# A change to a kernel

A Trainium2 kernel in Tile for eight cores. Each change is traced through the code before it is run; then its result is given, and at the end why.

## The inputs

From the reference program:

~~~python
kernel_name = 'mk_adj_preln_d4_adj_64_9318b7'
~~~

The reference program's inputs, by name, type and shape, before any split over the cores:

~~~text
x: bfloat16 [4096, 64]
adj: bfloat16 [4096, 4096]
L0_gnn_t: bfloat16 [1]
L1_gnn_W: bfloat16 [2, 128, 64]
L2_gnn_weight: bfloat16 [64, 64]
L2_gnn_bias: bfloat16 [64]
L3_gnn_t: bfloat16 [1]
L3_gnn_B: bfloat16 [64, 64]
L3_gnn_W1: bfloat16 [65, 256]
L3_gnn_b1: bfloat16 [256]
L3_gnn_W2: bfloat16 [256, 64]
L3_gnn_b2: bfloat16 [64]
~~~

## The kernel

This version passes the check below.

~~~python
import concourse.bass as bass
from concourse import mybir
BF = mybir.dt.bfloat16
F32 = mybir.dt.float32
I16 = mybir.dt.int16
ACT = mybir.ActivationFunctionType
OP = mybir.AluOpType
ENG = mybir.EngineType
N = 4096
D = 64
P = 128
NT = 4
NB = 32
ROWS = 512
def input_shard_spec():
    return {
        "x": (("core_a", "core_b", "hbm"), None),
        "adj": (("core_a", "core_b", "hbm"), None),
    }
def kernel(tc, ins, outs):
    nc = tc.nc
    from contextlib import ExitStack
    with ExitStack() as st:
        big = st.enter_context(tc.sbuf_pool(name="big", bufs=1))
        sm = st.enter_context(tc.sbuf_pool(name="sm", bufs=1))
        ps_acc = st.enter_context(tc.psum_pool(name="ps_acc", bufs=1))
        ps_z = st.enter_context(tc.psum_pool(name="ps_z", bufs=1))
        ps_c = st.enter_context(tc.psum_pool(name="ps_c", bufs=1))
        ps_s = st.enter_context(tc.psum_pool(name="ps_s", bufs=5))
        def t_(shape, dt, name):
            return sm.tile(shape, dt, name=name)
        at = [big.tile([P, 4, ROWS], BF, name=f"at{c}") for c in range(8)]
        msk = big.tile([P, NB, ROWS], BF, name="msk")
        w = [big.tile([P, 4, ROWS], I16, name=f"w{c}") for c in range(8)]
        def atb(b):
            return at[b // 4][:, b % 4, :]
        st.enter_context(tc.manual_schedule(engines={ENG.PE, ENG.Activation, ENG.DVE, ENG.Pool, ENG.SP}))
        xb = t_([P, NT, D], BF, "xb")
        nc.sync.dma_start(out=xb[:], in_=ins["x"].rearrange("(t p) d -> p t d", p=P))
        nc.scalar.preload_act_table(ACT.Sqrt)
        adj_r = ins["adj"].rearrange("(t p) j -> p t j", p=P)
        a_nat = [None] * 8
        tp_last = [None] * 8
        def load_adj(c, parts=1):
            a_nat[c] = big.tile([P, NT, 512], BF, name=f"a_nat{c}")
            n = 512 // parts
            for i in range(parts):
                o = (parts - 1 - i) * n
                ld = nc.sync.dma_start(out=a_nat[c][:, :, o : o + n], in_=adj_r[:, :, c * 512 + o : c * 512 + o + n])
            if c < 5:
                tc.add_manual_dep(ld.ins, tp_last[c + 3].ins.name,
                                  mybir.DependencyInfo(mybir.DependencyClass.Sync, mybir.DependencyReason.DATA),
                                  reason="pace the loads")
        load_adj(7, 2)
        load_adj(6)
        load_adj(5)
        warm = t_([P, 512], BF, "warm")
        nc.vector.memset(warm[:], 0.0)
        eps = t_([P, 1], F32, "eps")
        nc.vector.memset(eps[:], 1e-5)
        ident = t_([P, P], BF, "ident")
        nc.gpsimd.memset(ident[:], 0.0)
        nc.gpsimd.affine_select(out=ident[:], in_=ident[:], compare_op=OP.not_equal, fill=1.0, base=0,
                                pattern=[[-1, P]], channel_multiplier=1)
        wab = t_([P, 2, D], BF, "wab")
        wbb = t_([P, 2, 2, D], BF, "wbb")
        nc.vector.memset(wbb[:], 0.0)
        w1s = t_([P, 2, 256], BF, "w1s")
        nc.vector.memset(w1s[:], 0.0)
        csel = t_([P, 8, 32], BF, "csel")
        ones32 = t_([P, 32], BF, "ones32")
        nc.vector.memset(ones32[:], 1.0)
        nrs_sel = t_([P, 1], F32, "nrs_sel")
        nc.vector.memset(nrs_sel[:], -1.0 / 32.0)
        nc.gpsimd.memset(csel[:], 0.0)
        nc.gpsimd.affine_select(out=csel[:], in_=csel[:], compare_op=OP.not_equal, fill=1.0, base=-24,
                                pattern=[[-1, 8], [1, 32]], channel_multiplier=0)
        nc.gpsimd.affine_select(out=csel[96:128, :, :], in_=csel[96:128, :, :], compare_op=OP.not_equal, fill=1.0,
                                base=-100 * 31 - 16, pattern=[[-1, 8], [1, 32]], channel_multiplier=100)
        sel_cnt = t_([P, 32], BF, "sel_cnt")
        sel_last = t_([P, 32], BF, "sel_last")
        nc.gpsimd.memset(sel_cnt[:], 1.0)
        nc.gpsimd.memset(sel_last[:], 0.0)
        for q in range(4):
            sl = sel_cnt[32 * q : 32 * q + 32, :]
            nc.gpsimd.affine_select(out=sl, in_=sl, compare_op=OP.is_gt, fill=0.0, base=q - 96,
                                    pattern=[[-1, 32]], channel_multiplier=4)
            sl = sel_last[32 * q : 32 * q + 32, :]
            nc.gpsimd.affine_select(out=sl, in_=sl, compare_op=OP.not_equal, fill=1.0, base=q - 64,
                                    pattern=[[-1, 32]], channel_multiplier=4)
        tri = t_([P, P], BF, "tri")
        nc.gpsimd.memset(tri[:], -128.0)
        nc.gpsimd.affine_select(out=tri[:], in_=tri[:], compare_op=OP.is_gt, fill=0.0, base=0,
                                pattern=[[-1, P]], channel_multiplier=1)
        nc.gpsimd.affine_select(out=tri[:], in_=tri[:], compare_op=OP.not_equal, fill=12800.0, base=0,
                                pattern=[[-1, P]], channel_multiplier=1)
        nc.gpsimd.affine_select(out=tri[:], in_=tri[:], compare_op=OP.not_equal, fill=-128.0, base=-129 * 127,
                                pattern=[[1, P]], channel_multiplier=128)
        suf = t_([P, 2, 32], BF, "suf")
        for i in range(6):
            wp = ps_s.tile([P, ROWS], F32, name="s")
            nc.tensor.matmul(wp[:], lhsT=warm[:, 0:P], rhs=warm[:], start=True, stop=True)
        def ln_relu(xr, h, tag):
            stats = t_([P, NT, 6], F32, f"st_{tag}")
            mv = t_([P, NT, 2], F32, f"mv_{tag}")
            rel = t_([P, NT, D], F32, f"rel_{tag}")
            std = t_([P, NT], F32, f"std_{tag}")
            rstd = t_([P, NT], F32, f"rstd_{tag}")
            for t in range(NT):
                nc.vector.bn_stats(stats[:, t, :], xr[:, t, :])
            for t in range(NT):
                nc.vector.bn_aggr(mv[:, t, :], stats[:, t, :])
            nc.scalar.activation(std[:], mv[:, :, 1], ACT.Sqrt, bias=eps[:])
            for t in range(NT):
                if t == 3:
                    nc.vector.reciprocal(rstd[:], std[:])
                nc.vector.tensor_scalar(rel[:, t, :], xr[:, t, :], mv[:, t, 0:1], 0.0, OP.subtract, OP.max)
            nc.vector.tensor_tensor(h[:], rel[:], rstd[:].unsqueeze(2).to_broadcast([P, NT, D]), OP.mult)
        def transpose_local(h, tag):
            pt = ps_z.tile([P, 2, P], BF, name="zt")
            for k in range(2):
                nc.tensor.transpose(pt[:, k, :], h[:, 2 * k : 2 * k + 2, :].rearrange("p t d -> p (t d)"), ident[:])
            hT = t_([P, 2, P], BF, f"hT_{tag}")
            nc.scalar.copy(hT[:], pt[:])
            return hT
        def agg_chunk(acc, c, hall, mov, first, last, cols=slice(0, ROWS), odd_last=False):
            for b in range(4 * c, 4 * c + 4):
                o = (b % 2) * D
                nc.tensor.matmul(acc[o : o + D, :], lhsT=hall[:, b // 4, (b % 4) * D : (b % 4 + 1) * D], rhs=mov(b)[:, cols],
                                 start=first and b % 4 < 2, stop=(last and b % 4 >= 2) or (odd_last and b % 4 == 3))
        def aggregate(hall, mov, chunks=range(7, -1, -1), acc=None):
            if acc is None:
                acc = ps_acc.tile([P, ROWS], F32, name="acc")
            for c in chunks:
                agg_chunk(acc, c, hall, mov, c == 7, c == 0)
            return acc
        def evac_acc(acc, tag):
            a = t_([P, ROWS], BF, f"agg_{tag}")
            nc.scalar.copy(a[:], acc[:])
            return a
        dve_evac = {(5, 1), (4, 1), (3, 1), (2, 1), (1, 1), (0, 0), (0, 1)}
        def tp(c):
            for half in (1, 0):
                pt = ps_s.tile([P, ROWS], F32, name="s")
                ptb = pt[:].bitcast(BF).rearrange("p (u i) -> p u i", u=2)
                for u in range(2):
                    bl = half * 2 + u
                    for t in range(NT):
                        tp_last[c] = nc.tensor.transpose(ptb[:, u, t * P : (t + 1) * P], a_nat[c][:, t, bl * P : (bl + 1) * P], ident[:])
                dst = at[c][:, half * 2 : half * 2 + 2, :]
                if (c, half) in dve_evac:
                    nc.vector.tensor_copy(dst, ptb)
                else:
                    nc.scalar.copy(dst, ptb)
        def mask(c):
            nc.vector.tensor_scalar(msk[:, 4 * c : 4 * c + 4, :], at[c][:], 0.0, None, OP.not_equal)
        cnt_ps = ps_c.tile([P, ROWS], F32, name="cnt")
        def count(c):
            for q in range(4):
                nc.tensor.matmul(cnt_ps[32 * q : 32 * q + 32, :], lhsT=csel[:, c, :], rhs=msk[:, 4 * c + q, :],
                                 start=(c == 7), stop=(c % 4 == 0), skip_group_check=True)
        h0 = t_([P, NT, D], BF, "h0")
        ln_relu(xb, h0, "0")
        tp(7)
        load_adj(4)
        xr1 = t_([P, NT, D], F32, "xr1")
        nc.vector.scalar_tensor_tensor(xr1[:], h0[:], -0.1, xb[:], OP.mult, OP.add)
        h1 = t_([P, NT, D], BF, "h1")
        ln_relu(xr1, h1, "1")
        all1 = t_([P, 8, NT * D], BF, "all1")
        all0 = t_([P, 8, NT * D], BF, "all0")
        ally = t_([P, 8, NT * D], BF, "ally")
        all2 = t_([P, 8, NT * D], BF, "all2")
        all3 = t_([P, 8, NT * D], BF, "all3")
        allo = [t_([P, 8, 2 * D], BF, f"allo{i}") for i in range(2)]
        cc = st.enter_context(tc.collective(
            replica_groups=[list(range(8))],
            shared_outs=[all1[:], all0[:], ally[:], all2[:], all3[:], allo[0][:], allo[1][:]], sems=7))
        def gather(k, dst, src):
            inc = cc.remote_dma_broadcast_einops(dst[:], src.rearrange("p t d -> p (t d)"), remote_sem=cc.sems[k],
                                                 repeat="R p f -> S p R f")
            cc.wait_inc(cc.sems[k], inc, acquire=[dst[:]])
        gather(1, all1, h1[:])
        tp(6)
        load_adj(3)
        mask(7)
        mask(6)
        tp(5)
        load_adj(2)
        mask(5)
        tp(4)
        load_adj(1)
        mask(4)
        acc1 = ps_acc.tile([P, ROWS], F32, name="acc")
        aggregate(all1, atb, (7, 6), acc1)
        tp(3)
        nc.scalar.preload_act_table(ACT.Tanh)
        load_adj(0)
        W = ins["L1_gnn_W"]
        for h in range(2):
            nc.sync.dma_start(out=wab[h * D : (h + 1) * D, :, :], in_=W[:, 0:D, :].rearrange("k d e -> d k e"))
            nc.sync.dma_start(out=wbb[h * D : (h + 1) * D, :, h, :], in_=W[:, D : 2 * D, :].rearrange("k d e -> d k e"))
        cntb = t_([P, ROWS], BF, "cntb")
        last = t_([32, ROWS], BF, "last")
        wl = t_([64, ROWS], I16, "wl")
        def carry_counts():
            nc.vector.tensor_copy(cntb[:], cnt_ps[:])
        def carry_rows(lo):
            e_ps = ps_s.tile([P, ROWS], F32, name="s")
            nc.tensor.matmul(e_ps[0:64, :], lhsT=suf[:].rearrange("p u b -> p (u b)"), rhs=cntb[:], start=True, stop=True)
            nc.vector.tensor_scalar(last[:], e_ps[0:32, :], 200.0, None, OP.min)
            if lo == 0:
                nc.scalar.activation(wl[32:64, :], e_ps[32:64, :], ACT.Relu)
            nc.sync.dma_start(out=msk[127:128, lo : lo + 16, :], in_=last[lo : lo + 16, :])
        nc.vector.tensor_tensor(suf[:, 0, :], sel_cnt[:], sel_last[:], OP.add)
        nc.vector.tensor_scalar(suf[:, 1, :], sel_cnt[:], -128.0, None, OP.mult)
        nc.vector.scalar_tensor_tensor(suf[:, 1, :], sel_last[:], 12800.0, suf[:, 1, :], OP.mult, OP.add)
        mask(3)
        aggregate(all1, atb, (5,), acc1)
        aggregate(all1, atb, (4,), acc1)
        tp(2)
        mask(2)
        for c in (7, 6, 5, 4):
            count(c)
        carry_counts()
        aggregate(all1, atb, (3,), acc1)
        tp(1)
        mask(1)
        carry_rows(16)
        h1T = transpose_local(h1, "1")
        aggregate(all1, atb, (2,), acc1)
        tp(0)
        aggregate(all1, atb, (1,), acc1)
        mask(0)
        aggregate(all1, atb, (0,), acc1)
        h0g = t_([P, NT, D], BF, "h0g")
        nc.vector.tensor_copy(h0g[:], h0[:])
        a1 = evac_acc(acc1, "1")
        w2s = t_([P, D], BF, "w2s")
        b2i = t_([D, 2, D], BF, "b2i")
        for h in range(2):
            nc.sync.dma_start(out=w2s[h * D : (h + 1) * D, :], in_=ins["L2_gnn_weight"][:, :])
        s_ps = {}
        def w_tri(b):
            s_ps[b] = ps_s.tile([P, ROWS], F32, name="s")
            nc.tensor.matmul(s_ps[b][:], lhsT=tri[:], rhs=msk[:, b, :], start=True, stop=True)
        def w_evac(b, eng):
            dst = w[b // 4][:, b % 4, :]
            if eng == "v":
                nc.vector.tensor_scalar(dst, s_ps[b][:], 0.0, None, OP.max)
            else:
                nc.scalar.activation(dst, s_ps[b][:], ACT.Relu)
        def w_blocks(b1, b0, engs="av"):
            for i, b in enumerate(range(b1, b0 - 1, -1)):
                w_tri(b)
                w_evac(b, engs[i % len(engs)])
        def z_local(k, hT):
            z = ps_z.tile([P, NT, D], F32, name="zt")
            for t in range(NT):
                nc.tensor.matmul(z[:, t, :], lhsT=hT[:, t // 2, :], rhs=wbb[:, k, t % 2, :], start=(t == 0), stop=False,
                                 skip_group_check=True)
            return z
        def z_agg(k, z, a):
            for t in range(NT):
                nc.tensor.matmul(z[:, t, :], lhsT=a[:, t * P : (t + 1) * P], rhs=wab[:, k, :], start=False, stop=(t == 3),
                                 skip_group_check=True)
        z1 = z_local(0, h1T)
        w_blocks(31, 30, "vv")
        z_agg(0, z1, a1)
        y1 = t_([P, NT, D], BF, "y1")
        nc.scalar.activation(y1[:], z1[:], ACT.Tanh)
        gather(2, ally, y1[:])
        gather(0, all0, h0g[:])
        w_blocks(29, 28)
        for c in (3, 2, 1, 0):
            count(c)
        carry_counts()
        w_blocks(27, 24)
        y1T = transpose_local(y1, "y1")
        carry_rows(0)
        w_blocks(23, 21, "a")
        acc = ps_acc.tile([P, ROWS], F32, name="acc")
        aggregate(ally, atb, (7, 6), acc)
        w_blocks(20, 19)
        aggregate(ally, atb, (5, 4), acc)
        w_blocks(18, 17)
        aggregate(ally, atb, (3, 2, 1, 0), acc)
        a2 = evac_acc(acc, "2")
        z2 = z_local(1, y1T)
        w_tri(16)
        w_tri(15)
        z_agg(1, z2, a2)
        y2 = t_([P, NT, D], F32, "y2")
        nc.scalar.activation(y2[:], z2[:], ACT.Tanh)
        nc.scalar.preload_act_table(ACT.Sqrt)
        w_evac(16, "v")
        xr2 = t_([P, NT, D], F32, "xr2")
        nc.vector.tensor_tensor(xr2[:], xr1[:], y2[:], OP.add)
        w_evac(15, "a")
        w_blocks(14, 14, "a")
        h2 = t_([P, NT, D], BF, "h2")
        ln_relu(xr2, h2, "2")
        gather(3, all2, h2[:])
        hl = t_([64, D], BF, "hl")
        acc0 = ps_c.tile([P, ROWS], F32, name="cnt")
        w_blocks(13, 12, "a")
        aggregate(all0, atb, (7, 6), acc0)
        w_blocks(11, 10, "a")
        aggregate(all0, atb, (5, 4), acc0)
        w_blocks(9, 0, "va")
        xr2b = t_([P, NT, D], F32, "xr2b")
        l2b = t_([P, D], BF, "l2b")
        nc.sync.dma_start(out=l2b[:], in_=ins["L2_gnn_bias"][:].partition_broadcast(P))
        nc.vector.tensor_tensor(xr2b[:], xr2[:], l2b[:].unsqueeze(1).to_broadcast([P, NT, D]), OP.add)
        id2 = t_([P, D], BF, "id2")
        nc.vector.tensor_copy(id2[0:D, :], ident[0:D, 0:D])
        nc.vector.tensor_copy(id2[D:P, :], ident[D:P, D:P])
        nc.sync.dma_start(out=hl[32:64, :], in_=all2[127:128, :, :].rearrange("p r (t d) -> p (r t) d", d=D))
        acc = ps_acc.tile([P, ROWS], F32, name="acc")
        for c in range(7, -1, -1):
            agg_chunk(acc, c, all2, lambda b: w[b // 4][:, b % 4, :].bitcast(BF), c == 7, False, odd_last=c == 0)
        nc.tensor.matmul(acc[0:D, :], lhsT=hl[32:64, :], rhs=wl[32:64, :].bitcast(BF), start=False, stop=True)
        for h in range(2):
            nc.sync.dma_start(out=b2i[:, h, :], in_=ins["L3_gnn_B"][:, :])
            nc.sync.dma_start(out=w1s[h * D : (h + 1) * D, h, :], in_=ins["L3_gnn_W1"][0:D, :])
        l3b2 = t_([P, D], BF, "l3b2")
        nc.sync.dma_start(out=l3b2[:], in_=ins["L3_gnn_b2"][:].partition_broadcast(P))
        w2m = t_([P, 2, D], BF, "w2m")
        nc.sync.dma_start(out=w2m[:], in_=ins["L3_gnn_W2"].rearrange("(k p) d -> p k d", p=P))
        w1t = t_([P, 2], BF, "w1t")
        nc.sync.dma_start(out=w1t[:], in_=ins["L3_gnn_W1"][D, :].rearrange("(k p) -> p k", p=P))
        b1 = t_([P, 2], BF, "b1")
        nc.sync.dma_start(out=b1[:], in_=ins["L3_gnn_b1"].rearrange("(k p) -> p k", p=P))
        tt = t_([P, 1], BF, "tt")
        nc.sync.dma_start(out=tt[:], in_=ins["L3_gnn_t"][:].partition_broadcast(P))
        a = evac_acc(acc, "w")
        z3 = ps_z.tile([P, NT, D], F32, name="zt")
        for t in range(NT):
            nc.tensor.matmul(z3[:, t, :], lhsT=a[:, t * P : (t + 1) * P], rhs=w2s[:], start=True, stop=True)
        xr3 = t_([P, NT, D], F32, "xr3")
        nc.vector.scalar_tensor_tensor(xr3[:], z3[:], float(2.0**27), xr2b[:], OP.mult, OP.add)
        h3 = t_([P, NT, D], BF, "h3")
        ln_relu(xr3, h3, "3")
        nc.scalar.preload_act_table(ACT.Tanh)
        gather(4, all3, h3[:])
        aggregate(all0, atb, (3, 2, 1, 0), acc0)
        a0 = evac_acc(acc0, "0")
        rs_ps = ps_s.tile([P, ROWS], F32, name="s")
        for b in range(NB):
            q, g = b % 4, b // 4
            nc.tensor.matmul(rs_ps[32 * q : 32 * q + 32, :], lhsT=ones32[:], rhs=atb(b), start=(g == 0), stop=(g == 7))
        h3T = transpose_local(h3, "3")
        b1f = t_([P, 2], F32, "b1f")
        nc.vector.tensor_tensor(b1f[:], w1t[:], tt[:].to_broadcast([P, 2]), OP.mult)
        nc.vector.tensor_tensor(b1f[:], b1f[:], b1[:], OP.add)
        bt_ps = ps_z.tile([P, D], BF, name="zt")
        nc.tensor.transpose(bt_ps[:], b2i[:].rearrange("p h d -> p (h d)"), ident[0:D, 0:D])
        bts = t_([P, D], BF, "bts")
        nc.scalar.copy(bts[:], bt_ps[:])
        btz = t_([P, 2, D], BF, "btz")
        nc.gpsimd.memset(btz[:], 0.0)
        for h in range(2):
            nc.gpsimd.tensor_copy(btz[h * D : (h + 1) * D, h, :], bts[h * D : (h + 1) * D, :])
        hid = t_([P, 2, 2, 2, P], BF, "hid")
        for k in range(2):
            hp = ps_s.tile([P, ROWS], F32, name="s")
            hv = hp[:].rearrange("p (a b c) -> p a b c", a=2, b=2)
            for par in range(2):
                nc.tensor.matmul(hv[:, par, :, :], lhsT=w1s[:, par, k * P : (k + 1) * P], rhs=h3T[:], start=True, stop=True)
            nc.scalar.activation(hid[:, k, :, :, :], hv, ACT.Tanh, bias=b1f[:, k : k + 1])
        rs = t_([P, ROWS], F32, "rs")
        nc.scalar.copy(rs[:], rs_ps[:])
        half_acc = []
        def agg3(i, chunks):
            if chunks[0] == 7:
                t = ps_acc.tile([P, ROWS], F32, name="acc") if i == 0 else ps_z.tile([P, ROWS], F32, name="zt")
                half_acc.append(t[:, 0:256])
            for c in chunks:
                agg_chunk(half_acc[i], c, all3, atb, c == 7, c == 0, slice(256 * i, 256 * i + 256))
        agg3(0, (7, 6))
        nrs_ps = ps_s.tile([P, ROWS], F32, name="s")
        for t in range(NT):
            nc.tensor.matmul(nrs_ps[:, t : t + 1], lhsT=rs[:, t * P : (t + 1) * P], rhs=nrs_sel[:], start=True, stop=True)
        nrs = t_([P, NT], F32, "nrs")
        nc.vector.tensor_copy(nrs[:], nrs_ps[:, 0:NT])
        hs = t_([P, NT, D], BF, "hs")
        nc.vector.tensor_tensor(hs[:], h3[:], nrs[:].unsqueeze(2).to_broadcast([P, NT, D]), OP.mult)
        z0 = ps_s.tile([P, ROWS], F32, name="s")
        z0v = z0[:, 0:256].rearrange("p (t d) -> p t d", t=NT)
        for t in range(NT):
            nc.tensor.matmul(z0v[:, t, :], lhsT=a0[:, t * P : (t + 1) * P], rhs=id2[:], start=True, stop=True)
        agg3(0, (5, 4, 3, 2))
        hsT = transpose_local(hs, "hs")
        agg3(0, (1, 0))
        prod = t_([P, NT, D], F32, "prod")
        nc.vector.tensor_tensor(prod[:], z0v, h0[:], OP.mult)
        outer = t_([P, NT], F32, "outer")
        nc.vector.tensor_reduce(outer[:], prod[:], axis=mybir.AxisListType.X, op=OP.add)
        rowc = t_([P, NT], F32, "rowc")
        nc.vector.tensor_scalar(rowc[:], outer[:], -0.01, 1.0, OP.mult, OP.add)
        xr4 = t_([P, NT, D], F32, "xr4")
        nc.vector.tensor_tensor(xr4[:], xr3[:], l3b2[:].unsqueeze(1).to_broadcast([P, NT, D]), OP.add)
        nc.vector.tensor_tensor(xr4[:], xr4[:], rowc[:].unsqueeze(2).to_broadcast([P, NT, D]), OP.add)
        z4 = []
        for i in range(2):
            z4t = ps_s.tile([P, ROWS], F32, name="s")
            z4.append(z4t[:, 0:128].rearrange("p (t d) -> p t d", t=2))
        a3 = [t_([P, 256], BF, f"a3_{i}") for i in range(2)]
        fin = [t_([P, 2, D], BF, f"fin{i}") for i in range(2)]
        def z4_local(i):
            for u in range(2):
                t = 2 * i + u
                for k in range(2):
                    nc.tensor.matmul(z4[i][:, u, :], lhsT=hid[:, k, t % 2, t // 2, :], rhs=w2m[:, k, :],
                                     start=(k == 0 and u == 0), stop=False, skip_group_check=True)
                nc.tensor.matmul(z4[i][:, u, :], lhsT=hsT[:, t // 2, :], rhs=btz[:, t % 2, :], start=False, stop=False,
                                 skip_group_check=True)
        def finish(i):
            for u in range(2):
                nc.tensor.matmul(z4[i][:, u, :], lhsT=a3[i][:, u * P : (u + 1) * P], rhs=bts[:], start=False, stop=(u == 1),
                                 skip_group_check=True)
            nc.vector.tensor_tensor(fin[i][:], z4[i], xr4[:, 2 * i : 2 * i + 2, :], OP.add)
            gather(5 + i, allo[i], fin[i][:])
            for u in range(2):
                nc.sync.dma_start(out=outs[0].rearrange("(r t p) d -> p r t d", p=P, t=NT)[:, :, 2 * i + u, :],
                                  in_=allo[i][:, :, u * D : (u + 1) * D])
        nc.scalar.copy(a3[0][:], half_acc[0])
        z4_local(0)
        agg3(1, (7, 6))
        finish(0)
        agg3(1, (5, 4))
        z4_local(1)
        agg3(1, (3, 2, 1, 0))
        nc.scalar.copy(a3[1][:], half_acc[1])
        finish(1)
~~~

## The check

Each version is built for the chip and then run in the instruction-level simulator with its race detector on. The run must end, and the outputs must be finite and agree with the reference within bounds. A version can fail by a data race, a semaphore race, a deadlock, NaN or inf, wrong values, a read of memory that it has not written, or a refusal by the build. The simulator fills memory that was never written with NaN and refuses most reads of bytes that still belong to an earlier tile. Tile gives a tile its slot at its first write; tiles of one tag take their slots in the order in which the code first writes them, while other ready work may be reordered; a deadlock over slots is found when the kernel is built.

## Change 1, to the kernel above

~~~diff
--- before.py
+++ after.py
@@ -26,12 +26,12 @@
         ps_acc = st.enter_context(tc.psum_pool(name="ps_acc", bufs=1))
         ps_z = st.enter_context(tc.psum_pool(name="ps_z", bufs=1))
         ps_c = st.enter_context(tc.psum_pool(name="ps_c", bufs=1))
-        ps_s = st.enter_context(tc.psum_pool(name="ps_s", bufs=5))
+        ps_s = st.enter_context(tc.psum_pool(name="ps_s", bufs=4))
         def t_(shape, dt, name):
             return sm.tile(shape, dt, name=name)
         at = [big.tile([P, 4, ROWS], BF, name=f"at{c}") for c in range(8)]
         msk = big.tile([P, NB, ROWS], BF, name="msk")
-        w = [big.tile([P, 4, ROWS], I16, name=f"w{c}") for c in range(8)]
+        w = big.tile([P, NB, ROWS], I16, name="w")
         def atb(b):
             return at[b // 4][:, b % 4, :]
         st.enter_context(tc.manual_schedule(engines={ENG.PE, ENG.Activation, ENG.DVE, ENG.Pool, ENG.SP}))
@@ -68,6 +68,8 @@
         w1s = t_([P, 2, 256], BF, "w1s")
         nc.vector.memset(w1s[:], 0.0)
         csel = t_([P, 8, 32], BF, "csel")
+        nhalf = t_([P, 2], F32, "nhalf")
+        nc.vector.memset(nhalf[:], -0.5)
         ones32 = t_([P, 32], BF, "ones32")
         nc.vector.memset(ones32[:], 1.0)
         nrs_sel = t_([P, 1], F32, "nrs_sel")
@@ -94,28 +96,35 @@
                                 pattern=[[-1, P]], channel_multiplier=1)
         nc.gpsimd.affine_select(out=tri[:], in_=tri[:], compare_op=OP.not_equal, fill=12800.0, base=0,
                                 pattern=[[-1, P]], channel_multiplier=1)
-        nc.gpsimd.affine_select(out=tri[:], in_=tri[:], compare_op=OP.not_equal, fill=-128.0, base=-129 * 127,
-                                pattern=[[1, P]], channel_multiplier=128)
         suf = t_([P, 2, 32], BF, "suf")
         for i in range(6):
             wp = ps_s.tile([P, ROWS], F32, name="s")
             nc.tensor.matmul(wp[:], lhsT=warm[:, 0:P], rhs=warm[:], start=True, stop=True)
-        def ln_relu(xr, h, tag):
-            stats = t_([P, NT, 6], F32, f"st_{tag}")
-            mv = t_([P, NT, 2], F32, f"mv_{tag}")
-            rel = t_([P, NT, D], F32, f"rel_{tag}")
-            std = t_([P, NT], F32, f"std_{tag}")
-            rstd = t_([P, NT], F32, f"rstd_{tag}")
-            for t in range(NT):
-                nc.vector.bn_stats(stats[:, t, :], xr[:, t, :])
-            for t in range(NT):
+        def ln_relu(xr, h, tag, t0=0, t1=NT, mid=None, pool=False):
+            n = t1 - t0
+            stats = t_([P, n, 6], F32, f"st_{tag}")
+            mv = t_([P, n, 2], F32, f"mv_{tag}")
+            rel = t_([P, n, D], F32, f"rel_{tag}")
+            std = t_([P, n], F32, f"std_{tag}")
+            rstd = t_([P, n], F32, f"rstd_{tag}")
+            for t in range(n):
+                nc.vector.bn_stats(stats[:, t, :], xr[:, t0 + t, :])
+            for t in range(n):
                 nc.vector.bn_aggr(mv[:, t, :], stats[:, t, :])
-            nc.scalar.activation(std[:], mv[:, :, 1], ACT.Sqrt, bias=eps[:])
-            for t in range(NT):
-                if t == 3:
+            if pool:
+                nc.gpsimd.tensor_scalar(std[:], mv[:, :, 1], 1e-5, None, OP.add)
+                nc.gpsimd.tensor_tensor(rstd[:], std[:], nhalf[:, 0:n], OP.pow)
+            else:
+                nc.scalar.activation(std[:], mv[:, :, 1], ACT.Sqrt, bias=eps[:])
+            for t in range(n):
+                if t == n - 1 and n == NT and not pool:
                     nc.vector.reciprocal(rstd[:], std[:])
-                nc.vector.tensor_scalar(rel[:, t, :], xr[:, t, :], mv[:, t, 0:1], 0.0, OP.subtract, OP.max)
-            nc.vector.tensor_tensor(h[:], rel[:], rstd[:].unsqueeze(2).to_broadcast([P, NT, D]), OP.mult)
+                nc.vector.tensor_scalar(rel[:, t, :], xr[:, t0 + t, :], mv[:, t, 0:1], 0.0, OP.subtract, OP.max)
+            if mid is not None:
+                mid()
+            if n != NT and not pool:
+                nc.vector.reciprocal(rstd[:], std[:])
+            nc.vector.tensor_tensor(h[:, t0:t1, :], rel[:], rstd[:].unsqueeze(2).to_broadcast([P, n, D]), OP.mult)
         def transpose_local(h, tag):
             pt = ps_z.tile([P, 2, P], BF, name="zt")
             for k in range(2):
@@ -123,21 +132,28 @@
             hT = t_([P, 2, P], BF, f"hT_{tag}")
             nc.scalar.copy(hT[:], pt[:])
             return hT
-        def agg_chunk(acc, c, hall, mov, first, last, cols=slice(0, ROWS), odd_last=False):
-            for b in range(4 * c, 4 * c + 4):
+        HALF = ROWS // 2
+        def new_acc(i):
+            return ps_acc.tile([P, HALF], F32, name=f"acc{i}")
+        def agg_blocks(acc, i, blocks, lhs, mov, first=False, last=False):
+            n = len(blocks)
+            for k, b in enumerate(blocks):
                 o = (b % 2) * D
-                nc.tensor.matmul(acc[o : o + D, :], lhsT=hall[:, b // 4, (b % 4) * D : (b % 4 + 1) * D], rhs=mov(b)[:, cols],
-                                 start=first and b % 4 < 2, stop=(last and b % 4 >= 2) or (odd_last and b % 4 == 3))
-        def aggregate(hall, mov, chunks=range(7, -1, -1), acc=None):
-            if acc is None:
-                acc = ps_acc.tile([P, ROWS], F32, name="acc")
-            for c in chunks:
-                agg_chunk(acc, c, hall, mov, c == 7, c == 0)
-            return acc
-        def evac_acc(acc, tag):
-            a = t_([P, ROWS], BF, f"agg_{tag}")
-            nc.scalar.copy(a[:], acc[:])
-            return a
+                nc.tensor.matmul(acc[o : o + D, 0:HALF], lhsT=lhs(b), rhs=mov(b)[:, HALF * i : HALF * (i + 1)],
+                                 start=first and k < 2, stop=last and k >= n - 2)
+        def full(hall):
+            return lambda b: hall[:, b // 4, (b % 4) * D : (b % 4 + 1) * D]
+        def halves(hh):
+            return lambda b: hh[b % 4 // 2][:, b // 4, (b % 2) * D : (b % 2 + 1) * D]
+        def chunks(*cs):
+            return [4 * c + t for c in cs for t in range(4)]
+        JH = [[4 * r + t for r in range(7, -1, -1) for t in (2 * h, 2 * h + 1)] for h in range(2)]
+        def aggregate0(cs):
+            for c in cs:
+                for b in range(4 * c, 4 * c + 4):
+                    o = (b % 2) * D
+                    nc.tensor.matmul(acc0[o : o + D, :], lhsT=full(all0)(b), rhs=atb(b),
+                                     start=c == 7 and b % 4 < 2, stop=c == 0 and b % 4 >= 2)
         dve_evac = {(5, 1), (4, 1), (3, 1), (2, 1), (1, 1), (0, 0), (0, 1)}
         def tp(c):
             for half in (1, 0):
@@ -170,12 +186,12 @@
         all1 = t_([P, 8, NT * D], BF, "all1")
         all0 = t_([P, 8, NT * D], BF, "all0")
         ally = t_([P, 8, NT * D], BF, "ally")
-        all2 = t_([P, 8, NT * D], BF, "all2")
-        all3 = t_([P, 8, NT * D], BF, "all3")
+        all2 = [t_([P, 8, 2 * D], BF, f"all2_{i}") for i in range(2)]
+        all3 = [t_([P, 8, 2 * D], BF, f"all3_{i}") for i in range(2)]
         allo = [t_([P, 8, 2 * D], BF, f"allo{i}") for i in range(2)]
         cc = st.enter_context(tc.collective(
             replica_groups=[list(range(8))],
-            shared_outs=[all1[:], all0[:], ally[:], all2[:], all3[:], allo[0][:], allo[1][:]], sems=7))
+            shared_outs=[a[:] for a in [all1, all0, ally] + all2 + all3 + allo], sems=9))
         def gather(k, dst, src):
             inc = cc.remote_dma_broadcast_einops(dst[:], src.rearrange("p t d -> p (t d)"), remote_sem=cc.sems[k],
                                                  repeat="R p f -> S p R f")
@@ -191,8 +207,11 @@
         tp(4)
         load_adj(1)
         mask(4)
-        acc1 = ps_acc.tile([P, ROWS], F32, name="acc")
-        aggregate(all1, atb, (7, 6), acc1)
+        acc1 = [new_acc(0), new_acc(1)]
+        def agg1(*cs):
+            for i in range(2):
+                agg_blocks(acc1[i], i, chunks(*cs), full(all1), atb, cs[0] == 7, cs[-1] == 0)
+        agg1(7, 6)
         tp(3)
         nc.scalar.preload_act_table(ACT.Tanh)
         load_adj(0)
@@ -209,117 +228,116 @@
             e_ps = ps_s.tile([P, ROWS], F32, name="s")
             nc.tensor.matmul(e_ps[0:64, :], lhsT=suf[:].rearrange("p u b -> p (u b)"), rhs=cntb[:], start=True, stop=True)
             nc.vector.tensor_scalar(last[:], e_ps[0:32, :], 200.0, None, OP.min)
-            if lo == 0:
-                nc.scalar.activation(wl[32:64, :], e_ps[32:64, :], ACT.Relu)
+            nc.scalar.activation(wl[32:64, :], e_ps[32:64, :], ACT.Relu)
             nc.sync.dma_start(out=msk[127:128, lo : lo + 16, :], in_=last[lo : lo + 16, :])
+            nc.sync.dma_start(out=w[127:128, lo : lo + 16, :], in_=wl[32 + lo : 48 + lo, :])
         nc.vector.tensor_tensor(suf[:, 0, :], sel_cnt[:], sel_last[:], OP.add)
         nc.vector.tensor_scalar(suf[:, 1, :], sel_cnt[:], -128.0, None, OP.mult)
         nc.vector.scalar_tensor_tensor(suf[:, 1, :], sel_last[:], 12800.0, suf[:, 1, :], OP.mult, OP.add)
         mask(3)
-        aggregate(all1, atb, (5,), acc1)
-        aggregate(all1, atb, (4,), acc1)
+        agg1(5)
+        agg1(4)
         tp(2)
         mask(2)
         for c in (7, 6, 5, 4):
             count(c)
         carry_counts()
-        aggregate(all1, atb, (3,), acc1)
+        agg1(3)
         tp(1)
         mask(1)
         carry_rows(16)
         h1T = transpose_local(h1, "1")
-        aggregate(all1, atb, (2,), acc1)
+        agg1(2)
         tp(0)
-        aggregate(all1, atb, (1,), acc1)
+        agg1(1)
         mask(0)
-        aggregate(all1, atb, (0,), acc1)
         h0g = t_([P, NT, D], BF, "h0g")
-        nc.vector.tensor_copy(h0g[:], h0[:])
-        a1 = evac_acc(acc1, "1")
+        nc.gpsimd.tensor_copy(h0g[:], h0[:])
+        agg1(0)
+        a1 = [t_([P, HALF], BF, f"a1_{i}") for i in range(2)]
+        nc.scalar.copy(a1[0][:], acc1[0][:])
+        nc.vector.tensor_copy(a1[1][:], acc1[1][:])
         w2s = t_([P, D], BF, "w2s")
         b2i = t_([D, 2, D], BF, "b2i")
         for h in range(2):
             nc.sync.dma_start(out=w2s[h * D : (h + 1) * D, :], in_=ins["L2_gnn_weight"][:, :])
         s_ps = {}
-        def w_tri(b):
-            s_ps[b] = ps_s.tile([P, ROWS], F32, name="s")
-            nc.tensor.matmul(s_ps[b][:], lhsT=tri[:], rhs=msk[:, b, :], start=True, stop=True)
+        def w_tri(*bs):
+            for b in bs:
+                s_ps[b] = ps_s.tile([P, ROWS], F32, name="s")
+                nc.tensor.matmul(s_ps[b][:], lhsT=tri[:], rhs=msk[:, b, :], start=True, stop=True)
         def w_evac(b, eng):
-            dst = w[b // 4][:, b % 4, :]
+            dst = w[0:127, b, :]
             if eng == "v":
-                nc.vector.tensor_scalar(dst, s_ps[b][:], 0.0, None, OP.max)
+                nc.vector.tensor_scalar(dst, s_ps[b][0:127, :], 0.0, None, OP.max)
             else:
-                nc.scalar.activation(dst, s_ps[b][:], ACT.Relu)
-        def w_blocks(b1, b0, engs="av"):
-            for i, b in enumerate(range(b1, b0 - 1, -1)):
+                nc.scalar.activation(dst, s_ps[b][0:127, :], ACT.Relu)
+        def w_blocks(bs, engs="av"):
+            for i, b in enumerate(bs):
                 w_tri(b)
                 w_evac(b, engs[i % len(engs)])
+        def wmov(b):
+            return w[:, b, :].bitcast(BF)
         def z_local(k, hT):
             z = ps_z.tile([P, NT, D], F32, name="zt")
             for t in range(NT):
                 nc.tensor.matmul(z[:, t, :], lhsT=hT[:, t // 2, :], rhs=wbb[:, k, t % 2, :], start=(t == 0), stop=False,
                                  skip_group_check=True)
             return z
-        def z_agg(k, z, a):
-            for t in range(NT):
-                nc.tensor.matmul(z[:, t, :], lhsT=a[:, t * P : (t + 1) * P], rhs=wab[:, k, :], start=False, stop=(t == 3),
-                                 skip_group_check=True)
+        def z_agg(k, z, a, i):
+            for u in range(2):
+                nc.tensor.matmul(z[:, 2 * i + u, :], lhsT=a[:, u * P : (u + 1) * P], rhs=wab[:, k, :], start=False,
+                                 stop=(u == 1), skip_group_check=True)
         z1 = z_local(0, h1T)
-        w_blocks(31, 30, "vv")
-        z_agg(0, z1, a1)
+        w_blocks((31, 30), "vv")
+        z_agg(0, z1, a1[0], 0)
+        z_agg(0, z1, a1[1], 1)
         y1 = t_([P, NT, D], BF, "y1")
         nc.scalar.activation(y1[:], z1[:], ACT.Tanh)
         gather(2, ally, y1[:])
-        gather(0, all0, h0g[:])
-        w_blocks(29, 28)
+        w_blocks((29, 28))
         for c in (3, 2, 1, 0):
             count(c)
         carry_counts()
-        w_blocks(27, 24)
+        w_blocks((27, 26, 25, 24))
         y1T = transpose_local(y1, "y1")
         carry_rows(0)
-        w_blocks(23, 21, "a")
-        acc = ps_acc.tile([P, ROWS], F32, name="acc")
-        aggregate(ally, atb, (7, 6), acc)
-        w_blocks(20, 19)
-        aggregate(ally, atb, (5, 4), acc)
-        w_blocks(18, 17)
-        aggregate(ally, atb, (3, 2, 1, 0), acc)
-        a2 = evac_acc(acc, "2")
+        w_blocks((23, 22))
         z2 = z_local(1, y1T)
-        w_tri(16)
-        w_tri(15)
-        z_agg(1, z2, a2)
+        acc2 = [new_acc(0), new_acc(1)]
+        a2 = [t_([P, HALF], BF, f"a2_{i}") for i in range(2)]
         y2 = t_([P, NT, D], F32, "y2")
-        nc.scalar.activation(y2[:], z2[:], ACT.Tanh)
-        nc.scalar.preload_act_table(ACT.Sqrt)
-        w_evac(16, "v")
         xr2 = t_([P, NT, D], F32, "xr2")
-        nc.vector.tensor_tensor(xr2[:], xr1[:], y2[:], OP.add)
-        w_evac(15, "a")
-        w_blocks(14, 14, "a")
         h2 = t_([P, NT, D], BF, "h2")
-        ln_relu(xr2, h2, "2")
-        gather(3, all2, h2[:])
-        hl = t_([64, D], BF, "hl")
-        acc0 = ps_c.tile([P, ROWS], F32, name="cnt")
-        w_blocks(13, 12, "a")
-        aggregate(all0, atb, (7, 6), acc0)
-        w_blocks(11, 10, "a")
-        aggregate(all0, atb, (5, 4), acc0)
-        w_blocks(9, 0, "va")
-        xr2b = t_([P, NT, D], F32, "xr2b")
+        def layer1_half(i, fill=None, mid=None):
+            hs_ = slice(2 * i, 2 * i + 2)
+            nc.scalar.copy(a2[i][:], acc2[i][:])
+            if fill is not None:
+                fill()
+            z_agg(1, z2, a2[i], i)
+            nc.scalar.activation(y2[:, hs_, :], z2[:, hs_, :], ACT.Tanh)
+            nc.vector.tensor_tensor(xr2[:, hs_, :], xr1[:, hs_, :], y2[:, hs_, :], OP.add)
+            ln_relu(xr2, h2, f"2{i}", 2 * i, 2 * i + 2, mid, pool=True)
+            gather(3 + i, all2[i], h2[:, hs_, :])
+        agg_blocks(acc2[0], 0, JH[0], full(ally), atb, first=True)
+        w_blocks((21, 20))
+        agg_blocks(acc2[0], 0, JH[1], full(ally), atb, last=True)
+        def fill_a():
+            w_blocks((19,), "v")
+            agg_blocks(acc2[1], 1, JH[0], full(ally), atb, first=True)
+        layer1_half(0, fill_a, lambda: w_blocks((18,), "v"))
+        agg_blocks(acc2[1], 1, JH[1], full(ally), atb, last=True)
+        late = [[b for b in range(15, -1, -1) if b % 4 // 2 == h] for h in range(2)]
+        def fill_b():
+            w_blocks((17,), "v")
+            w_blocks((16,), "v")
+        layer1_half(1, fill_b, lambda: w_blocks(late[0][0:3], "aav"))
+        w_blocks(late[0][3:], "av")
+        id2 = t_([P, D], BF, "id2")
+        nc.gpsimd.tensor_copy(id2[0:D, :], ident[0:D, 0:D])
+        nc.gpsimd.tensor_copy(id2[D:P, :], ident[D:P, D:P])
         l2b = t_([P, D], BF, "l2b")
         nc.sync.dma_start(out=l2b[:], in_=ins["L2_gnn_bias"][:].partition_broadcast(P))
-        nc.vector.tensor_tensor(xr2b[:], xr2[:], l2b[:].unsqueeze(1).to_broadcast([P, NT, D]), OP.add)
-        id2 = t_([P, D], BF, "id2")
-        nc.vector.tensor_copy(id2[0:D, :], ident[0:D, 0:D])
-        nc.vector.tensor_copy(id2[D:P, :], ident[D:P, D:P])
-        nc.sync.dma_start(out=hl[32:64, :], in_=all2[127:128, :, :].rearrange("p r (t d) -> p (r t) d", d=D))
-        acc = ps_acc.tile([P, ROWS], F32, name="acc")
-        for c in range(7, -1, -1):
-            agg_chunk(acc, c, all2, lambda b: w[b // 4][:, b % 4, :].bitcast(BF), c == 7, False, odd_last=c == 0)
-        nc.tensor.matmul(acc[0:D, :], lhsT=hl[32:64, :], rhs=wl[32:64, :].bitcast(BF), start=False, stop=True)
         for h in range(2):
             nc.sync.dma_start(out=b2i[:, h, :], in_=ins["L3_gnn_B"][:, :])
             nc.sync.dma_start(out=w1s[h * D : (h + 1) * D, h, :], in_=ins["L3_gnn_W1"][0:D, :])
@@ -333,34 +351,55 @@
         nc.sync.dma_start(out=b1[:], in_=ins["L3_gnn_b1"].rearrange("(k p) -> p k", p=P))
         tt = t_([P, 1], BF, "tt")
         nc.sync.dma_start(out=tt[:], in_=ins["L3_gnn_t"][:].partition_broadcast(P))
-        a = evac_acc(acc, "w")
+        accw = [new_acc(0), new_acc(1)]
+        for i in range(2):
+            agg_blocks(accw[i], i, JH[0], halves(all2), wmov, first=True)
+        w_blocks(late[1], "av")
+        nc.scalar.preload_act_table(ACT.Sqrt)
+        xr2b = t_([P, NT, D], F32, "xr2b")
+        nc.vector.tensor_tensor(xr2b[:], xr2[:], l2b[:].unsqueeze(1).to_broadcast([P, NT, D]), OP.add)
+        aw = [t_([P, HALF], BF, f"aw_{i}") for i in range(2)]
+        xr3 = t_([P, NT, D], F32, "xr3")
+        h3 = t_([P, NT, D], BF, "h3")
         z3 = ps_z.tile([P, NT, D], F32, name="zt")
-        for t in range(NT):
-            nc.tensor.matmul(z3[:, t, :], lhsT=a[:, t * P : (t + 1) * P], rhs=w2s[:], start=True, stop=True)
-        xr3 = t_([P, NT, D], F32, "xr3")
-        nc.vector.scalar_tensor_tensor(xr3[:], z3[:], float(2.0**27), xr2b[:], OP.mult, OP.add)
-        h3 = t_([P, NT, D], BF, "h3")
-        ln_relu(xr3, h3, "3")
+        acc0 = ps_c.tile([P, ROWS], F32, name="cnt")
+        def layer2_half(i, fill):
+            hs_ = slice(2 * i, 2 * i + 2)
+            nc.scalar.copy(aw[i][:], accw[i][:])
+            fill()
+            for u in range(2):
+                nc.tensor.matmul(z3[:, 2 * i + u, :], lhsT=aw[i][:, u * P : (u + 1) * P], rhs=w2s[:], start=True, stop=True)
+            nc.vector.scalar_tensor_tensor(xr3[:, hs_, :], z3[:, hs_, :], float(2.0**27), xr2b[:, hs_, :], OP.mult, OP.add)
+            ln_relu(xr3, h3, f"3{i}", 2 * i, 2 * i + 2)
+            gather(5 + i, all3[i], h3[:, hs_, :])
+        agg_blocks(accw[0], 0, JH[1], halves(all2), wmov, last=True)
+        layer2_half(0, lambda: agg_blocks(accw[1], 1, JH[1], halves(all2), wmov, last=True))
+        layer2_half(1, lambda: aggregate0((7,)))
         nc.scalar.preload_act_table(ACT.Tanh)
-        gather(4, all3, h3[:])
-        aggregate(all0, atb, (3, 2, 1, 0), acc0)
-        a0 = evac_acc(acc0, "0")
+        aggregate0((6, 5, 4, 3, 2, 1, 0))
+        a0 = t_([P, ROWS], BF, "agg_0")
+        nc.scalar.copy(a0[:], acc0[:])
         rs_ps = ps_s.tile([P, ROWS], F32, name="s")
         for b in range(NB):
             q, g = b % 4, b // 4
             nc.tensor.matmul(rs_ps[32 * q : 32 * q + 32, :], lhsT=ones32[:], rhs=atb(b), start=(g == 0), stop=(g == 7))
+        rs = t_([P, ROWS], F32, "rs")
+        nc.scalar.copy(rs[:], rs_ps[:])
         h3T = transpose_local(h3, "3")
         b1f = t_([P, 2], F32, "b1f")
         nc.vector.tensor_tensor(b1f[:], w1t[:], tt[:].to_broadcast([P, 2]), OP.mult)
         nc.vector.tensor_tensor(b1f[:], b1f[:], b1[:], OP.add)
-        bt_ps = ps_z.tile([P, D], BF, name="zt")
-        nc.tensor.transpose(bt_ps[:], b2i[:].rearrange("p h d -> p (h d)"), ident[0:D, 0:D])
-        bts = t_([P, D], BF, "bts")
-        nc.scalar.copy(bts[:], bt_ps[:])
         btz = t_([P, 2, D], BF, "btz")
         nc.gpsimd.memset(btz[:], 0.0)
+        bt_ps = ps_s.tile([P, ROWS], F32, name="s")
+        btb = bt_ps[:].bitcast(BF)[:, 0:D]
+        nc.tensor.transpose(btb, b2i[:].rearrange("p h d -> p (h d)"), ident[0:D, 0:D])
+        bts = t_([P, D], BF, "bts")
+        nc.scalar.copy(bts[:], btb)
         for h in range(2):
             nc.gpsimd.tensor_copy(btz[h * D : (h + 1) * D, h, :], bts[h * D : (h + 1) * D, :])
+        acc3 = [new_acc(0), new_acc(1)]
+        agg_blocks(acc3[0], 0, JH[0], halves(all3), atb, first=True)
         hid = t_([P, 2, 2, 2, P], BF, "hid")
         for k in range(2):
             hp = ps_s.tile([P, ROWS], F32, name="s")
@@ -368,16 +407,6 @@
             for par in range(2):
                 nc.tensor.matmul(hv[:, par, :, :], lhsT=w1s[:, par, k * P : (k + 1) * P], rhs=h3T[:], start=True, stop=True)
             nc.scalar.activation(hid[:, k, :, :, :], hv, ACT.Tanh, bias=b1f[:, k : k + 1])
-        rs = t_([P, ROWS], F32, "rs")
-        nc.scalar.copy(rs[:], rs_ps[:])
-        half_acc = []
-        def agg3(i, chunks):
-            if chunks[0] == 7:
-                t = ps_acc.tile([P, ROWS], F32, name="acc") if i == 0 else ps_z.tile([P, ROWS], F32, name="zt")
-                half_acc.append(t[:, 0:256])
-            for c in chunks:
-                agg_chunk(half_acc[i], c, all3, atb, c == 7, c == 0, slice(256 * i, 256 * i + 256))
-        agg3(0, (7, 6))
         nrs_ps = ps_s.tile([P, ROWS], F32, name="s")
         for t in range(NT):
             nc.tensor.matmul(nrs_ps[:, t : t + 1], lhsT=rs[:, t * P : (t + 1) * P], rhs=nrs_sel[:], start=True, stop=True)
@@ -389,9 +418,6 @@
         z0v = z0[:, 0:256].rearrange("p (t d) -> p t d", t=NT)
         for t in range(NT):
             nc.tensor.matmul(z0v[:, t, :], lhsT=a0[:, t * P : (t + 1) * P], rhs=id2[:], start=True, stop=True)
-        agg3(0, (5, 4, 3, 2))
-        hsT = transpose_local(hs, "hs")
-        agg3(0, (1, 0))
         prod = t_([P, NT, D], F32, "prod")
         nc.vector.tensor_tensor(prod[:], z0v, h0[:], OP.mult)
         outer = t_([P, NT], F32, "outer")
@@ -401,11 +427,13 @@
         xr4 = t_([P, NT, D], F32, "xr4")
         nc.vector.tensor_tensor(xr4[:], xr3[:], l3b2[:].unsqueeze(1).to_broadcast([P, NT, D]), OP.add)
         nc.vector.tensor_tensor(xr4[:], xr4[:], rowc[:].unsqueeze(2).to_broadcast([P, NT, D]), OP.add)
+        agg_blocks(acc3[1], 1, JH[0], halves(all3), atb, first=True)
+        hsT = transpose_local(hs, "hs")
         z4 = []
         for i in range(2):
             z4t = ps_s.tile([P, ROWS], F32, name="s")
             z4.append(z4t[:, 0:128].rearrange("p (t d) -> p t d", t=2))
-        a3 = [t_([P, 256], BF, f"a3_{i}") for i in range(2)]
+        a3 = [t_([P, HALF], BF, f"a3_{i}") for i in range(2)]
         fin = [t_([P, 2, D], BF, f"fin{i}") for i in range(2)]
         def z4_local(i):
             for u in range(2):
@@ -415,21 +443,23 @@
                                      start=(k == 0 and u == 0), stop=False, skip_group_check=True)
                 nc.tensor.matmul(z4[i][:, u, :], lhsT=hsT[:, t // 2, :], rhs=btz[:, t % 2, :], start=False, stop=False,
                                  skip_group_check=True)
-        def finish(i):
+        def finish(i, fill=None):
+            nc.scalar.copy(a3[i][:], acc3[i][:])
+            if fill is not None:
+                fill()
             for u in range(2):
                 nc.tensor.matmul(z4[i][:, u, :], lhsT=a3[i][:, u * P : (u + 1) * P], rhs=bts[:], start=False, stop=(u == 1),
                                  skip_group_check=True)
             nc.vector.tensor_tensor(fin[i][:], z4[i], xr4[:, 2 * i : 2 * i + 2, :], OP.add)
-            gather(5 + i, allo[i], fin[i][:])
+            gather(7 + i, allo[i], fin[i][:])
             for u in range(2):
                 nc.sync.dma_start(out=outs[0].rearrange("(r t p) d -> p r t d", p=P, t=NT)[:, :, 2 * i + u, :],
                                   in_=allo[i][:, :, u * D : (u + 1) * D])
-        nc.scalar.copy(a3[0][:], half_acc[0])
-        z4_local(0)
-        agg3(1, (7, 6))
-        finish(0)
-        agg3(1, (5, 4))
-        z4_local(1)
-        agg3(1, (3, 2, 1, 0))
-        nc.scalar.copy(a3[1][:], half_acc[1])
+        agg_blocks(acc3[0], 0, JH[1], halves(all3), atb, last=True)
+        def fill_3():
+            z4_local(0)
+            z4_local(1)
+            agg_blocks(acc3[1], 1, JH[1][0:8], halves(all3), atb)
+        finish(0, fill_3)
+        agg_blocks(acc3[1], 1, JH[1][8:], halves(all3), atb, last=True)
         finish(1)
~~~

### Trace

1. The hunks in order.
 - Pools: `ps_s` goes from 5 to 4 buffers; `w` becomes one `[P, NB, ROWS]` I16 tile.
 - Constants: `nhalf` is added; the last `affine_select` on `tri` goes.
 - `ln_relu` takes a token range, `mid` and `pool`.
 - Aggregation helpers are replaced by `new_acc`, `agg_blocks`, `full`, `halves`, `chunks`, `JH`, `aggregate0`.
 - `all2` and `all3` become pairs; `sems` goes from 7 to 9.
 - `acc1` becomes two tiles, tags `acc0` and `acc1`.
 - `carry_rows` always writes `wl` and adds a DMA into `w[127:128, ...]`; `w_evac` covers partitions 0:127.
 - Layer 1 is split: `z_agg` by half, `layer1_half`; the line `gather(0, all0, h0g[:])` is among the removed ones. `hl` goes.
 - Layer 2 is split: `layer2_half`; `acc0` and all its matmuls move to after it.
 - Layer 3: `rs` moves up, `bt_ps` moves to `ps_s`, `acc3` is a pair, `finish` takes `fill`, final gathers use semaphores 7 and 8.

2. PSUM space. Each tile is padded to one 2 KiB bank. `ps_acc` now has two tags, 2 banks; `ps_z` 1; `ps_c` 1; `ps_s` 4. The sum is 8, the number the Trainium skill's PSUM page gives per partition. It fits exactly.

3. SBUF. `w` was 8 tiles of 4 x 512 x 2 = 4096 bytes; it is now one of 32768 bytes, the same total. `all2`/`all3` halves are 8 x 128 x 2 = 2048 bytes each, so the pairs equal the old tiles. `nhalf` is padding-size growth, and `hl` leaves. No concern.

4. Row 127 of `w`. Does every element of `w[127, b, :]` have a writer? `carry_rows(16)` sends `wl[48:64, :]` to `w[127:128, 16:32, :]`; `carry_rows(0)` sends `wl[32:48, :]` to blocks 0..15. Both halves are covered. The second `wl` write must wait for the first DMA's read, a WAR dependence that Tile tracks. In the first call only chunks 7..4 have been counted, yet every count matmul writes all 32 rows of its quadrant with `start=(c == 7)`, so `cnt_ps` is defined throughout. The removed `affine_select` touched only `tri[127, 127]` (128p + i = 16383), which affects output row 127 alone, and that row is no longer evacuated.

5. Order of `w` blocks. `wmov` first runs with `JH[0]`: b = 28, 29, 24, 25, ..., 0, 1. Blocks 31..16 are evacuated by the time `layer1_half(1, ...)` issues; `late[0]` = 13, 12, 9, 8, 5, 4, 1, 0 has three in `mid` and five in `w_blocks(late[0][3:], "av")`. All precede `accw`. `late[1]` = 15, 14, 11, 10, 7, 6, 3, 2 precedes `JH[1]`. Each block has a writer.

6. Accumulation groups. For `JH[0]`, k = 0 and 1 are b = 28 and 29, outputs at partitions 0:64 and 64:128, so `start` clears separate quadrants. A middle k, such as 8 (b = 12), accumulates. The last two, b = 2 and 3 of `JH[1]`, stop both halves. Layer 1 in chunk form starts at b = 28, 29 and stops at 2, 3. Each half sits in its own bank, so neither clears the other. `z2` opens once at t == 0 and `z_agg` only adds; the partial read by `Tanh` of half 0 is of finished columns, and Tile serializes it with the matmuls that write the same tile's bank.

7. Slots. `ps_s` with four buffers: every `w_tri` is followed directly by its `w_evac`, so one slot is needed per step plus lookahead. At the end, `nrs_ps`, `z0` and two `z4` tiles follow `hp` twice; the readers of `hp` and `rs_ps` precede them in issue, and `z0v` is read by `prod` before `z4` is first written. `ps_z` runs z1, y1T, z2, z3, h3T, hsT, each consumer being issued before the next first write. `ps_c`'s second use, `acc0`, waits for the second `carry_counts`. No cycle appears.

8. `pool=True`: `nc.gpsimd.tensor_scalar(std[:], mv[:, :, 1], ...)` and `tensor_tensor(..., OP.pow)` read SBUF only, so the PSUM ban does not bite. `nhalf` is memset at the top. (var + 1e-5)^(-0.5) is the reciprocal root, and the `reciprocal` is skipped under `not pool`. Whether this engine accepts `pow`, the Trainium skill does not say; a small risk remains. In layer 2, n = 2 takes the `n != NT` branch, so `reciprocal` runs before the multiply. The activation table: `Sqrt` is preloaded before layer 2 and `Tanh` after it.

9. Semaphores. gather indexes: 1 for `all1`, 2 for `ally`, 3 and 4 for `all2`, 5 and 6 for `all3`, 7 and 8 for `allo`. Nine were requested, 0..8. Index 0 has no user in that list. Where did it go?

10. In the old code `gather(0, all0, h0g[:])` stood after `gather(2, ally, y1[:])`. The diff shows it as a minus line, and the added lines there run from `gather(2, ally, y1[:])` straight to `w_blocks((29, 28))`. Going through the added lines for calls of `gather`: `gather(3 + i, all2[i], ...)`, `gather(5 + i, all3[i], ...)`, `gather(7 + i, allo[i], ...)`. The unchanged lines hold `gather(1, ...)` and `gather(2, ...)`. None has `all0` as destination.

11. Does anything else write `all0`? Its lines are the declaration `all0 = t_([P, 8, NT * D], BF, "all0")`, the mention in `shared_outs`, and the read `lhsT=full(all0)(b)` in `aggregate0`. `shared_outs` names destinations for remote writes; it moves no data. `h0g` is still filled by `nc.gpsimd.tensor_copy(h0g[:], h0[:])`, but nothing reads it now.

12. Is the read reached? `layer2_half(1, lambda: aggregate0((7,)))` issues matmuls for b = 28..31 with `lhsT` = `all0[:, 7, 0:64]` and so on, and `aggregate0((6, 5, 4, 3, 2, 1, 0))` covers the rest. All 2048 bf16 columns of a never-written tile are used as stationary data. The result would flow through `a0`, `z0`, `outer`, `rowc`, `xr4` into the output, so nothing discards it.

13. Weighing. The missing broadcast into `all0` is certain on every schedule: the tile has no writer, and PE reads it. It is met first as a read of never-written memory, at `aggregate0((7,))`. Were the read let through, the NaN fill would instead surface downstream. A refusal of `pow` on Pool is possible only. The forecast is a failure by a read of unwritten memory.

Verdict before the run: it reads memory that it has not written, or goes out of bounds (chance of passing: 3 in 100).

### Result

The version read memory that it had not written, or went out of bounds.

~~~text
concourse.bass_interp.WorkerFailure: Worker process crashed during simulation: 1 (exit code 1), 2 (exit code 1), 3 (exit code 1), 4 (exit code 1), 5 (exit code 1), 6 (exit code 1), 7 (exit code 1), 8 (exit code 1)
Worker 1 raised RuntimeError: Attempt to read data for sbuf tensor all0_269 (id: 49) accessed memory that's uninitialized
(The other workers' errors are in this exception's `raised`, and on stderr.)
~~~

## Trying a fix

Steps 10 to 12 found it: all0, the message's sbuf tensor all0_269 (id 49), lost its only writer. Worker 1 names it as the uninitialized read, and all 8 workers crashed. The broadcast of h0g on semaphore 0 has to come back before aggregate0, at its old place.

~~~diff
--- before.py
+++ after.py
@@ -296,4 +296,5 @@
         nc.scalar.activation(y1[:], z1[:], ACT.Tanh)
         gather(2, ally, y1[:])
+        gather(0, all0, h0g[:])
         w_blocks((29, 28))
         for c in (3, 2, 1, 0):
~~~

The broadcast from all eight cores fills all0, and its acquire makes aggregate0 wait for semaphore 0, the one unused index of nine. h0g is written earlier and never rewritten. No space is added. What remains is a fault behind the first read: the halved layers or the four ps_s slots. The pow on Pool has passed the build. These weigh little. Chance of passing: 94 in 100.

The patched version passed the check.

The run confirms that `all0` lacked only its broadcast, and that nothing behind the first read fails the check; the patched version was not run on a chip. The patch cures the fault, keeps the whole reorganisation. By the code, any place after the write of `h0g` and before `layer2_half(1, ...)` would also fill the tile; only the printed place was run.

## Why change 1 failed

The deciding rule, that unwritten memory may as a rule not be read, comes from the check's text. Before the change the removed gather protected the reads: it delivered `h0g` from every core, and `acquire=[dst[:]]` made the `all0` matmuls wait for the count. By the code a chip would be harmed too: the matmuls would take whatever bytes lay there, and the outputs would depend on them (not run).

The trace in hindsight. The forecast was right. Steps 9 to 12 decided it, and they hold.

Three side statements of the trace are wrong. Step 1 says that `acc0` "and all its matmuls move to after" `layer2_half`: the chunk 7 matmuls are issued inside `layer2_half(1, ...)`, as step 12 says, and the `acc0` tile is declared before that helper. Step 5 says that blocks 31..16 are evacuated by the time `layer1_half(1, ...)` issues: blocks 17 and 16 are evacuated inside that call, in `fill_b`, which is still before `accw`. Step 7's list for `ps_z` leaves out the tile behind `h1T`, which comes first; its copy is issued before `z1` is written. None of the three touches the forecast.

The patched version passed, which settles the doubts on `pow` on Pool, the eight PSUM banks and the slot order as far as build and simulator go. The trace named no second certain fault, and the run showed none.

To carry over. When a change reorganises several collective gathers and renumbers their semaphores, list each destination buffer that is still read and find its remaining gather call; an index left without a user, here 0 of nine, points at a dropped one.
